# A change to a kernel

A Trainium2 kernel in raw Bass for eight cores. Each change is traced through the code before it is run; then its result is given, and at the end why.

## The inputs

From the reference program:

~~~python
kernel_name = 'mk_recurrent_d1_jaxref_1024_cfa0e4'
def setup_inputs(seed: int = 0):
    np.random.seed(seed)
    _w = jnp.asarray
    def _L0_attn_setup():
        import jax, jax.numpy as jnp
        import numpy as np
        N_HEADS = 16
        WINDOW = 128
        EPS = 1e-06
        NEG_INF = -1e+30
        def _l2norm(t):
            n = jnp.sqrt(jnp.sum(t * t, axis=-1, keepdims=True))
            return t / jnp.maximum(n, EPS)
        key = jax.random.key(seed)
        ks = jax.random.split(key, 5)
        B, T, D = (2, 2048, 1024)
        scale = 1.0 / np.sqrt(D)
        return {'x': jax.random.normal(ks[0], (B, T, D), dtype=jnp.float32), 'Wq': jax.random.normal(ks[1], (D, D), dtype=jnp.float32) * scale, 'Wk': jax.random.normal(ks[2], (D, D), dtype=jnp.float32) * scale, 'Wv': jax.random.normal(ks[3], (D, D), dtype=jnp.float32) * scale, 'Wo': jax.random.normal(ks[4], (D, D), dtype=jnp.float32) * scale}
    _L0_attn_in = _L0_attn_setup()
    def _L0_ffn_setup():
        import jax, jax.numpy as jnp
        import numpy as np
        DIM = 1024
        HIDDEN = 3072
        SCALE = 1.0 / 127.0
        def _dequant(w_int, dtype):
            return w_int.astype(dtype) * jnp.asarray(SCALE, dtype)
        key = jax.random.key(seed)
        k_x, k_g, k_u, k_d = jax.random.split(key, 4)
        x = jax.random.normal(k_x, (4, 2048, DIM), dtype=jnp.float32)
        w_gate = jax.random.randint(k_g, (HIDDEN, DIM), -127, 128, dtype=jnp.int32)
        w_up = jax.random.randint(k_u, (HIDDEN, DIM), -127, 128, dtype=jnp.int32)
        w_down = jax.random.randint(k_d, (DIM, HIDDEN), -127, 128, dtype=jnp.int32)
        return {'x': x, 'w_gate': w_gate, 'w_up': w_up, 'w_down': w_down}
    _L0_ffn_in = _L0_ffn_setup()
    _d = {
        "L0_attn_x": _L0_attn_in["x"],
        "L0_attn_Wq": _L0_attn_in["Wq"],
        "L0_attn_Wk": _L0_attn_in["Wk"],
        "L0_attn_Wv": _L0_attn_in["Wv"],
        "L0_attn_Wo": _L0_attn_in["Wo"],
        "L0_ffn_w_gate": _L0_ffn_in["w_gate"],
        "L0_ffn_w_up": _L0_ffn_in["w_up"],
        "L0_ffn_w_down": _L0_ffn_in["w_down"],
    }
    _x0 = _d["L0_attn_x"]
    _d["L0_attn_x"] = jax.random.normal(jax.random.fold_in(jax.random.key(seed), 1), (32, 2048, 1024), dtype=_x0.dtype)
    del _x0
    return _d
~~~

## The kernel

This version passes the check below. Parts that the changes do not touch are left out, as marked.

~~~python
import numpy as np
import ml_dtypes
import contextlib
import concourse.bass as bass
import concourse.mybir as mybir
from concourse.bass_utils import run_bass_kernel_spmd
F32 = mybir.dt.float32
BF16 = mybir.dt.bfloat16
I32 = mybir.dt.int32
AF = mybir.ActivationFunctionType
ALU = mybir.AluOpType
AX = mybir.AxisListType
B, T, D, H, HD, WIN, FF = 32, 2048, 1024, 16, 64, 128, 3072
NCORES = 8
SEQ_PER_CORE = B // NCORES
NT = 512
TILES_PER_SEQ = T // NT
NTILES = SEQ_PER_CORE * TILES_PER_SEQ
LAST = NTILES - 1
TCN = NT // 128
DCN = D // 128
HCN = FF // 128
EPS_LN = 1e-5
EPS_L2 = 1e-6
C127 = float(np.float32(1.0 / 127.0))
C127SQ = float(np.float32(1.0 / 16129.0))
ATTN_W = ("wq", "wk", "wv", "wo")
def _make_consts():
# ... lines 29 to 39 left out
    return eb.astype(ml_dtypes.bfloat16), np.eye(128, dtype=ml_dtypes.bfloat16)
def pj_n(kind, g, eh, tc):
    at = 4 * eh + tc
    if kind == "q":
        return 16 + 24 * g + at
    at += 8 * (kind == "v")
    return at if g == 0 else 16 + 24 * (g - 1) + 8 + at
def nu_n(kind, g, eh, tc):
    at = 4 * eh + tc
    if kind == "q":
        return 8 + 16 * g + at
    return at if g == 0 else 16 * g + at
def vu_n(g, eh, tc):
    return 8 * g + 4 * eh + tc
def kt_n(kind, g, tc):
    if kind == "q":
        return 4 + 8 * g + tc
    return tc if g == 0 else 8 * g + tc
def two_keys(g, qb):
    return qb < 3 or (g % TILES_PER_SEQ < 3 and g < LAST)
QK_N = {}
for _g in range(NTILES):
    for _qb in range(TCN):
        for _ci in range(2 if two_keys(_g, _qb) else 1):
            QK_N[_g, _qb, _ci] = len(QK_N)
QK_END = [QK_N[g, 3, 1 if two_keys(g, 3) else 0] + 1 for g in range(NTILES)]
def fill_counts(g):
    proj = [1, 2, 1, 1, 2, 1, 1, 1] if g < LAST else [1, 2, 1, 6]
    attn = [3 if two_keys(g, qb) else 2 for qb in range(TCN)]
    return proj, attn
def build_nc():
    nc = bass.Bass("TRN2", target_bir_lowering=False)
    x_in = nc.dram_tensor("x", [SEQ_PER_CORE, T, D], F32, kind="ExternalInput").ap()
    w_in = {}
    for nm, shp, dt in [("wq", [D, D], F32), ("wk", [D, D], F32),
# ... lines 75 to 77 left out
        w_in[nm] = nc.dram_tensor(nm, shp, dt, kind="ExternalInput").ap()
    eb_in = nc.dram_tensor("eb", [2, 128, H * 128], BF16, kind="ExternalInput").ap()
    id_in = nc.dram_tensor("ident", [128, 128], BF16, kind="ExternalInput").ap()
    out = nc.dram_tensor("out", [SEQ_PER_CORE, T, D], F32, kind="ExternalOutput").ap()
    wT = {nm: nc.dram_tensor(nm + "T_s", [2, 128, 4096], BF16, kind="Internal").ap()
          for nm in ATTN_W}
    for nm in ("wg", "wu", "wd"):
        wT[nm] = nc.dram_tensor(nm + "T_s", [24, 128, 1024], BF16, kind="Internal").ap()
    def x_rows(g):
        s1, j1 = divmod(g, TILES_PER_SEQ)
        return x_in[s1, NT * j1:NT * (j1 + 1), :].rearrange("(tc tp) d -> tp tc d", tp=128)
    def out_rows(g, tc):
        s1, j1 = divmod(g, TILES_PER_SEQ)
        r0 = NT * j1 + 128 * tc
        return out[s1, r0:r0 + 128, :]
    with contextlib.ExitStack() as stack:
        def sb(name, shape, dt):
            return stack.enter_context(nc.sbuf_tensor(name, shape, dt))
        def ps(name, shape, dt):
            return stack.enter_context(nc.psum_tensor(name, shape, dt))
        def mk(name):
            return stack.enter_context(nc.semaphore(name))
        XL = sb("XL", [128, 4096], F32)
        XE = sb("XE", [128, 4096], F32)
        XN = [sb(f"XN{i}", [128, 4096], BF16) for i in range(2)]
        TM = sb("TM", [128, 4096], BF16)
        QF = sb("QF", [128, 4096], BF16)
        KF = [sb(f"KF{i}", [128, 4096], BF16) for i in range(2)]
        VP = [sb(f"VP{i}", [128, 4160], BF16) for i in range(2)]
        PT = sb("PT", [128, 4096], BF16)
        SBS = sb("SBS", [128, 4096], BF16)
        HID = sb("HID", [128, 12288], BF16)
        GBUF = sb("GBUF", [128, 1024], F32)
        AOF = sb("AOF", [128, 1024], BF16)
        SQ = sb("SQ", [128, 1024], F32)
        TSC = sb("TSC", [128, 1024], BF16)
        EB = sb("EB", [128, 4096], BF16)
        IDT = sb("IDT", [128, 128], BF16)
        CST = sb("CST", [128, 4], F32)
        STAT = sb("STAT", [128, 256], F32)
        WA = [sb(f"WA{i}", [128, 4096], BF16) for i in range(3)]
        WGU = [sb(f"WGU{i}", [128, 3072], BF16) for i in range(3)]
        WD = [sb(f"WD{i}", [128, 2048], BF16) for i in range(2)]
        psA = ps("psA", [128, 2048], F32)
        psB = ps("psB", [128, 2048], F32)
        def st(c, w=1):
            return STAT[:, c:c + w]
        def bank(b):
            return (psA if b < 4 else psB)[:, 512 * (b % 4):512 * (b % 4) + 512]
        LNS4, LNSS4, LNM4, LNMSQ4, LNV4, LNR4, LNMR4 = (4 * i for i in range(7))
        RZ0 = 160
        def gu_slot(i):
            return WGU[(i % 9) // 3][:, 1024 * (i % 3):1024 * (i % 3) + 1024]
        def wd_slot(hc2):
            return (WD[0][:, :], WD[1][:, :], WA[2][:, 0:2048], WA[2][:, 2048:4096])[hc2 % 4]
        def pin_attn(i):
            return (WD[0][:, 0:1024], WD[1][:, 0:1024], QF[:, 0:1024], QF[:, 1024:2048],
                    QF[:, 2048:3072], QF[:, 3072:4096])[i % 6]
        def pin_wd(i):
            return (WGU[0][:, 0:1536], WGU[1][:, 0:1536], WGU[2][:, 0:1536],
                    PT[:, 0:1536], PT[:, 2048:3584])[i % 5]
        def pin_gu(i):
            i %= 8
            return (WD[i][:, 0:1024] if i < 2 else
                    HID[:, 1024 * (i - 2):1024 * (i - 1)])
        eb_ld, id_ld, x_ld, xe_ld = mk("eb_ld"), mk("id_ld"), mk("x_ld"), mk("xe_ld")
        pina_ld = [mk(f"pina_ld{i}") for i in range(6)]
        pinw_ld = [mk(f"pinw_ld{i}") for i in range(5)]
        ping_ld = [mk(f"ping_ld{i}") for i in range(8)]
        wa_ld = [mk(f"wa_ld{i}") for i in range(3)]
        gu_ld = [mk(f"gu_ld{i}") for i in range(9)]
        wd_ld = [mk(f"wd_ld{i}") for i in range(4)]
        wT_st = {(nm, eh): mk(f"{nm}{eh}T_st") for nm in ATTN_W for eh in range(2)}
        wd_st = mk("wd_st")
        gu_st = [mk(f"gu_st{i}") for i in range(3)]
        out_st = mk("out_st")
        pa_done, pw_done, pg_done = mk("pa_done"), mk("pw_done"), mk("pg_done")
        xt_done, pj_done, kt_done = mk("xt_done"), mk("pj_done"), mk("kt_done")
        qk_even = mk("qk_even")
        qk_done, av_done, at_done = mk("qk_done"), mk("av_done"), mk("at_done")
        wo_done, ga_done, up_done, dn_done = mk("wo_done"), mk("ga_done"), mk("up_done"), mk("dn_done")
        pa_ev, pw_ev, pg_ev = mk("pa_ev"), mk("pw_ev"), mk("pg_ev")
        lnst, lnsq, lnap = mk("lnst"), mk("lnsq"), mk("lnap")
        xn_ev, sq_done, rt_done, kt_ev, v_ev = (mk("xn_ev"), mk("sq_done"), mk("rt_done"),
                                               mk("kt_ev"), mk("v_ev"))
        ex_done, ao_ev, s_ev, sil_done, gs_done = (mk("ex_done"), mk("ao_ev"), mk("s_ev"),
                                                  mk("sil_done"), mk("gs_done"))
        cst_done, ones_done = mk("cst_done"), mk("ones_done")
        lnrc, lnad, red_done, nrm_step, nrm_done = (mk("lnrc"), mk("lnad"), mk("red_done"),
                                                   mk("nrm_step"), mk("nrm_done"))
        em_done, rz_done, an_done, hid_done = (mk("em_done"), mk("rz_done"), mk("an_done"),
                                              mk("hid_done"))
        sg_done, ax_done = mk("sg_done"), mk("ax_done")
        ln_step = mk("ln_step")
        def pe_program(t):
            holder = {}
            def take(b):
                if b in holder:
                    t.wait_ge(*holder.pop(b))
            def xn_transpose(g):
                for tc in range(TCN):
                    t.wait_ge(lnad, 4 * g + tc + 1)
                    take(tc)
                    bc = bank(tc).bitcast(BF16)
                    for dc in range(DCN):
                        i = t.transpose(bc[:, 128 * dc:128 * dc + 128],
                                        TM[:, 1024 * tc + 128 * dc:1024 * tc + 128 * dc + 128],
                                        IDT[:, :])
                    i.then_inc(xt_done, 1)
                    holder[tc] = (xn_ev, 4 * g + tc + 1)
            def project(kind, g, eh, slot, load_n):
                t.wait_ge(wa_ld[slot], 16 * load_n)
                for tc in range(TCN):
                    t.wait_ge(xn_ev, 4 * g + tc + 1)
                    take(tc)
                    for dc in range(DCN):
# ... lines 194 to 197 left out
                    i.then_inc(pj_done, 1)
                    holder[tc] = ((v_ev, vu_n(g, eh, tc) + 1) if kind == "v" else
                                  (nrm_done, nu_n(kind, g, eh, tc) + 1))
            def qk_transpose(kind, g):
                for tc in range(TCN):
                    t.wait_ge(nrm_done, nu_n(kind, g, 1, tc) + 1)
                    take(tc)
                    bc = bank(tc).bitcast(BF16)
                    for ec in range(DCN):
                        i = t.transpose(bc[:, 128 * ec:128 * ec + 128],
                                        TM[:, 1024 * tc + 128 * ec:1024 * tc + 128 * ec + 128],
                                        IDT[:, :])
                    i.then_inc(kt_done, 1)
                    holder[tc] = (kt_ev, kt_n(kind, g, tc) + 1)
            def ffn_unit(g, hc):
                f = HCN * g + hc
# ... lines 214 to 232 left out
            def prep_gu(n):
                for j in range(3):
                    i = 3 * n + j
                    t.wait_ge(ping_ld[i % 8], 16 * (i // 8 + 1))
                    take(4 + j)
                    bc = bank(4 + j).bitcast(BF16)
                    src = pin_gu(i)
                    for c in range(8):
                        m = t.transpose(bc[:, 128 * c:128 * c + 128],
                                        src[:, 128 * c:128 * c + 128], IDT[:, :])
                    m.then_inc(pg_done, 1)
                    holder[4 + j] = (pg_ev, i + 1)
            def attend(g, qb, fill):
                n_ci = 2 if two_keys(g, qb) else 1
                for ci in range(n_ci):
                    kc = qb + ci
                    kf, kcc = (KF[g % 2], kc) if kc < TCN else (KF[(g + 1) % 2], 0)
                    if ci == 0 and qb == 0:
                        t.wait_ge(kt_ev, kt_n("q", g, 3) + 1)
                    if kc == TCN:
                        t.wait_ge(kt_ev, kt_n("k", g + 1, 3) + 1)
                    for b in range(4):
                        take(b)
# ... lines 256 to 269 left out
                    fill(1)
                t.wait_ge(v_ev, vu_n(g, 1, 3) + 1)
                if qb + n_ci > TCN:
                    t.wait_ge(v_ev, vu_n(g + 1, 1, 3) + 1)
                for b in range(4):
                    t.wait_ge(em_done, 4 * QK_N[g, qb, n_ci - 1] + b + 1)
                    take(b)
                    for h in range(4 * b, 4 * b + 4):
                        for ci in range(n_ci):
                            kc = qb + ci
                            vp, vcc = (VP[g % 2], kc) if kc < TCN else (VP[(g + 1) % 2], 0)
                            i = t.matmul(psA[:, 128 * h:128 * h + 65],
                                         PT[:, 2048 * ci + 128 * h:2048 * ci + 128 * h + 128],
# ... lines 283 to 297 left out
                for half in range(2):
                    n = 8 * g + 2 * qb + half
                    if qb == 0:
                        t.wait_ge(wa_ld[1 + half], 16 * ((4 + half if g < LAST else 3) + 3 * g))
                    take(2 + half)
                    for ec in range(DCN):
# ... lines 304 to 308 left out
            def down(g):
                for b in range(8):
                    take(b)
                for hc2 in range(12):
# ... lines 313 to 316 left out
                    for j in range(2):
                        hc = 2 * hc2 + j
                        for tc in range(TCN):
                            for dh in range(2):
                                i = t.matmul(bank(2 * tc + dh),
# ... lines 322 to 346 left out
            for i in range(16):
# ... lines 348 to 358 left out
                holder[b0 + 1] = (pw_ev, i + 1)
            for g in range(NTILES):
                at = [0]
                def fill(n):
                    for _ in range(n):
                        if g == 0 and at[0] < 16:
                            prep_gu(at[0])
                        elif g > 0 and at[0] < HCN:
                            ffn_unit(g, at[0])
                        at[0] += 1
# ... lines 369 to 374 left out
                fill(proj[2])
                if g < LAST:
                    project("k", g + 1, 0, 2, 3 + 3 * g)
                    fill(proj[3])
# ... lines 379 to 386 left out
                else:
                    fill(proj[3])
                for qb in range(TCN):
                    attend(g, qb, fill)
                if g == 0:
                    fill(16 - at[0])
                    for hc in range(HCN):
                        ffn_unit(0, hc)
                else:
                    fill(HCN - at[0])
                if g + 2 < NTILES:
                    xn_transpose(g + 2)
                down(g)
        def act_program(a):
            def ln_stats(g, tc):
                if tc == 0:
                    a.wait_ge(x_ld, 16 * (g + 1))
                xsl = XL[:, 1024 * tc:1024 * tc + 1024]
                if g > 2 and tc == 0:
                    a.wait_ge(ax_done, 4 * (g - 2))
                if g > 0 and tc == 0:
                    a.wait_ge(ln_step, 6 * g)
                a.activation(GBUF[:, :], xsl, AF.Copy, accum_out=st(LNS4 + tc)).then_inc(lnst, 1)
                a.wait_ge(lnst, 8 * g + 2 * tc + 1)
                a.activation(GBUF[:, :], xsl, AF.Square, accum_out=st(LNSS4 + tc)).then_inc(lnst, 1)
                a.wait_ge(lnst, 8 * g + 2 * tc + 2)
            def ln_root(g):
                a.wait_ge(ln_step, 6 * g + 5)
                if g > 0:
                    a.wait_ge(lnap, 4 * g)
                a.activation(st(LNR4, 4), st(LNV4, 4), AF.Sqrt).then_inc(lnsq, 1)
            def ln_apply(g):
                a.wait_ge(lnrc, g + 1)
                for tc in range(TCN):
                    if g == 1:
                        a.wait_ge(xt_done, tc + 1)
                    elif g > 1:
                        a.wait_ge(at_done, 4 * (g - 2) + tc + 1)
                    a.activation(TM[:, 1024 * tc:1024 * tc + 1024],
                                 XL[:, 1024 * tc:1024 * tc + 1024], AF.Copy,
                                 scale=st(LNR4 + tc)).then_inc(lnap, 1)
            def xn_evict(g):
                for tc in range(TCN):
                    a.wait_ge(xt_done, 4 * g + tc + 1)
                    a.copy(XN[g % 2][:, :].rearrange("p (dc t) -> p dc t", dc=DCN)
                           [:, :, 128 * tc:128 * tc + 128],
                           bank(tc).bitcast(BF16).rearrange("p (dc t) -> p dc t", dc=DCN)
                           ).then_inc(xn_ev, 1)
            def norm_half(kind, g, eh):
                for tc in range(TCN):
                    u = nu_n(kind, g, eh, tc)
                    r = 2 * tc + eh
                    sqo = 512 * (tc % 2)
                    a.wait_ge(pj_done, pj_n(kind, g, eh, tc) + 1)
                    if u > 1:
                        a.wait_ge(red_done, u - 1)
                    a.activation(SQ[:, sqo:sqo + 512], bank(tc), AF.Square).then_inc(sq_done, 1)
                    a.wait_ge(red_done, u + 1)
                    a.activation(st(40 + 16 * r, 8), st(32 + 16 * r, 8), AF.Sqrt
                                 ).then_inc(rt_done, 1)
            def qk_evict(kind, g):
                dst = QF if kind == "q" else KF[g % 2]
                for tc in range(TCN):
                    a.wait_ge(kt_done, kt_n(kind, g, tc) + 1)
                    if kind == "q" and g > 0 and tc == 0:
                        a.wait_ge(qk_done, QK_END[g - 1])
                    a.copy(dst[:, :].rearrange("p (ec t) -> p ec t", ec=DCN)
                           [:, :, 128 * tc:128 * tc + 128],
                           bank(tc).bitcast(BF16).rearrange("p (ec t) -> p ec t", ec=DCN)
                           ).then_inc(kt_ev, 1)
            def v_evict(g, eh):
                for tc in range(TCN):
                    a.wait_ge(pj_done, pj_n("v", g, eh, tc) + 1)
                    if g < 2 and eh == 0 and tc == 0:
                        a.wait_ge(ones_done, g + 1)
                    if g > 1 and eh == 0 and tc == 0:
                        a.wait_ge(av_done, 16 * (g - 1))
                    a.copy(VP[g % 2][:, :].rearrange("p (kc h c) -> p kc h c", kc=4, c=65)
                           [:, tc, 8 * eh:8 * eh + 8, 0:64],
                           bank(tc).rearrange("p (h c) -> p h c", h=8)).then_inc(v_ev, 1)
            def ffn_unit(g, hc):
                f = HCN * g + hc
                o = 512 * (hc % 2)
                a.wait_ge(ga_done, f + 1)
                if f > 1:
                    a.wait_ge(hid_done, f - 1)
                a.activation(TSC[:, o:o + 512], bank(4 + hc % 2), AF.Silu, scale=CST[:, 1:2]
                             ).then_inc(sil_done, 1)
            def prep_gu(n):
                stg = WGU[(16 + n) % 3]
                if n > 2:
                    a.wait_ge(gu_st[(16 + n) % 3], 48 * (n // 3))
                for j in range(3):
                    a.wait_ge(pg_done, 3 * n + j + 1)
                    a.copy(stg[:, :].rearrange("p (dc q) -> p dc q", q=384)
                           [:, :, 128 * j:128 * j + 128],
                           bank(4 + j).bitcast(BF16).rearrange("p (dc q) -> p dc q", dc=8)
                           ).then_inc(pg_ev, 1)
            def attend(g, qb, fill):
                n_ci = 2 if two_keys(g, qb) else 1
                for ci in range(n_ci):
                    n = QK_N[g, qb, ci]
                    if n > 0:
                        a.wait_ge(ex_done, 4 * n)
                    a.activation(st(200), CST[:, 0:1], AF.Exp)
                    a.wait_ge(qk_done, n + 1)
                    for b in range(4):
                        if 4 * g + qb > 0:
                            a.wait_ge(av_done, 4 * (4 * g + qb - 1) + b + 1)
                        o = 2048 * ci + 512 * b
                        a.activation(PT[:, o:o + 512], bank(b), AF.Exp).then_inc(ex_done, 1)
                    fill(1)
                fill(1)
                a.wait_ge(at_done, 4 * g + qb + 1)
                if 4 * g + qb > 0:
                    a.wait_ge(wo_done, 2 * (4 * g + qb))
                a.copy(AOF[:, :], bank(0).bitcast(BF16)).then_inc(ao_ev, 1)
                for half in range(2):
                    a.wait_ge(wo_done, 8 * g + 2 * qb + half + 1)
                    if g > 0:
                        a.wait_ge(sg_done, 4 * (g - 1) + qb + 1)
                    o = 1024 * qb + 512 * half
                    a.copy(SBS[:, o:o + 512], bank(2 + half)).then_inc(s_ev, 1)
            a.wait_ge(cst_done, 4)
            for g in range(2):
                for tc in range(TCN):
                    ln_stats(g, tc)
                ln_root(g)
                ln_apply(g)
                xn_evict(g)
            for i in range(32):
                j, r = divmod(i, 4)
                a.wait_ge(pa_done, i + 1)
                if j > 2 and r == 0:
                    a.wait_ge(wT_st[ATTN_W[(j - 3) // 2], (j - 3) % 2], 16)
                a.copy(WA[j % 3][:, :].rearrange("p (dc q) -> p dc q", q=512)
                       [:, :, 128 * r:128 * r + 128],
                       bank(r).bitcast(BF16).rearrange("p (dc q) -> p dc q", dc=8)
                       ).then_inc(pa_ev, 1)
            norm_half("k", 0, 0)
            norm_half("k", 0, 1)
            qk_evict("k", 0)
            v_evict(0, 0)
# ... lines 530 to 540 left out
            for g in range(NTILES):
                at = [0]
                def fill(n):
                    for _ in range(n):
                        if g == 0 and at[0] < 16:
                            prep_gu(at[0])
                        elif g > 0 and at[0] < HCN:
                            ffn_unit(g, at[0])
                        at[0] += 1
                proj, _attn = fill_counts(g)
                norm_half("q", g, 0)
                fill(proj[0])
                norm_half("q", g, 1)
                fill(proj[1])
                qk_evict("q", g)
                fill(proj[2])
                if g + 2 < NTILES:
                    ln_stats(g + 2, 0)
                    ln_stats(g + 2, 1)
                if g < LAST:
                    norm_half("k", g + 1, 0)
                    fill(proj[3])
                    norm_half("k", g + 1, 1)
                    fill(proj[4])
                    qk_evict("k", g + 1)
                    fill(proj[5])
                    v_evict(g + 1, 0)
                    fill(proj[6])
                    v_evict(g + 1, 1)
                    fill(proj[7])
                else:
                    fill(proj[3])
                if g + 2 < NTILES:
                    ln_stats(g + 2, 2)
                    ln_stats(g + 2, 3)
                    ln_root(g + 2)
                for qb in range(TCN):
                    attend(g, qb, fill)
                if g + 2 < NTILES:
                    ln_apply(g + 2)
                if g == 0:
                    fill(16 - at[0])
                    for hc in range(HCN):
                        ffn_unit(0, hc)
                else:
                    fill(HCN - at[0])
                if g + 2 < NTILES:
                    xn_evict(g + 2)
                a.wait_ge(dn_done, 12 * g + 12)
                for tc in range(TCN):
                    if 4 * g + tc > 0:
                        a.wait_ge(ax_done, 4 * g + tc)
                    for hh in range(2):
                        a.activation(GBUF[:, 512 * hh:512 * hh + 512], bank(2 * tc + hh),
                                     AF.Silu, scale=CST[:, 2:3]).then_inc(gs_done, 1)
        def dve_program(v):
            step = [0]
            def ln_recip(g):
                v.wait_ge(lnsq, g + 1)
                v.reciprocal(st(LNR4, 4), st(LNR4, 4)).then_inc(lnrc, 1)
            def ln_add(g):
                v.wait_ge(ln_step, 6 * g + 6)
                for tc in range(TCN):
                    v.wait_ge(lnap, 4 * g + tc + 1)
                    v.tensor_tensor(TM[:, 1024 * tc:1024 * tc + 1024],
                                    TM[:, 1024 * tc:1024 * tc + 1024],
                                    st(LNMR4 + tc).broadcast_to([128, 1024]), ALU.add
                                    ).then_inc(lnad, 1)
            def norm_half(kind, g, eh):
                for tc in range(TCN):
                    u = nu_n(kind, g, eh, tc)
                    r = 2 * tc + eh
                    ss, n8 = st(32 + 16 * r, 8), st(40 + 16 * r, 8)
                    sqo = 512 * (tc % 2)
                    v.wait_ge(sq_done, u + 1)
                    v.tensor_reduce(ss.rearrange("p (h u) -> p h u", u=1),
                                    SQ[:, sqo:sqo + 512].rearrange("p (h c) -> p h c", h=8),
                                    AX.X, ALU.add).then_inc(red_done, 1)
                    v.wait_ge(rt_done, u + 1)
                    v.tensor_scalar_max(n8, n8, EPS_L2).then_inc(nrm_step, 1)
                    step[0] += 1
                    v.wait_ge(nrm_step, step[0])
                    v.reciprocal(n8, n8).then_inc(nrm_step, 1)
                    step[0] += 1
                    v.wait_ge(nrm_step, step[0])
                    if kind == "k" and g == 0:
                        v.wait_ge(xt_done, 4 + tc + 1)
                    elif kind == "k":
                        v.wait_ge(kt_done, kt_n("q", g - 1, tc) + 1)
                    elif g == 0:
                        v.wait_ge(kt_done, kt_n("k", 0, tc) + 1)
                    elif g < LAST:
                        v.wait_ge(xt_done, 4 * (g + 1) + tc + 1)
                    else:
                        v.wait_ge(at_done, 4 * (g - 1) + tc + 1)
                    o = 1024 * tc + 512 * eh
                    v.tensor_tensor(TM[:, o:o + 512].rearrange("p (h c) -> p h c", h=8),
                                    bank(tc).rearrange("p (h c) -> p h c", h=8),
                                    n8.unsqueeze(2).broadcast_to([128, 8, 64]), ALU.mult
                                    ).then_inc(nrm_done, 1)
            def ffn_unit(g, hc):
                f = HCN * g + hc
                o = 512 * (hc % 2)
                v.wait_ge(up_done, f + 1)
                v.wait_ge(sil_done, f + 1)
                if g > 0:
                    v.wait_ge(dn_done, 12 * (g - 1) + hc // 2 + 1)
                v.tensor_tensor(HID[:, 512 * hc:512 * hc + 512], bank(6 + hc % 2),
                                TSC[:, o:o + 512], ALU.mult).then_inc(hid_done, 1)
            def attend(g, qb, fill):
                n_ci = 2 if two_keys(g, qb) else 1
                a_n = 4 * g + qb
                for ci in range(n_ci):
                    n = QK_N[g, qb, ci]
                    for b in range(4):
                        o = 2048 * ci + 512 * b
                        v.wait_ge(ex_done, 4 * n + b + 1)
                        v.tensor_tensor(PT[:, o:o + 512], PT[:, o:o + 512], EB[:, o:o + 512],
                                        ALU.mult).then_inc(em_done, 1)
                    fill(1)
                v.wait_ge(av_done, 4 * a_n + 4)
                rz = st(RZ0, 16)
                if a_n > 0:
                    v.wait_ge(an_done, a_n)
                v.reciprocal(rz.rearrange("p (h u) -> p h u", u=1),
                             psA[:, :].rearrange("p (h c) -> p h c", h=16)[:, :, 64:65]
                             ).then_inc(rz_done, 1)
                v.wait_ge(rz_done, a_n + 1)
                if g < LAST:
                    v.wait_ge(kt_done, kt_n("k", g + 1, qb) + 1)
                else:
                    v.wait_ge(kt_done, kt_n("q", g, qb) + 1)
                v.tensor_tensor(TM[:, 1024 * qb:1024 * qb + 1024].rearrange(
                                    "p (h c) -> p h c", h=16),
                                psA[:, :].rearrange("p (h c) -> p h c", h=16)[:, :, 0:64],
                                rz.unsqueeze(2).broadcast_to([128, 16, 64]), ALU.mult
                                ).then_inc(an_done, 1)
                fill(1)
            v.memset(CST[:, 0:1], EPS_LN).then_inc(cst_done, 1)
            v.memset(CST[:, 1:2], C127).then_inc(cst_done, 1)
            v.memset(CST[:, 2:3], C127SQ).then_inc(cst_done, 1)
            v.memset(CST[:, 3:4], -0.5).then_inc(cst_done, 1)
            for i in range(2):
                v.memset(VP[i][:, :].rearrange("p (kc h c) -> p kc h c", kc=4, c=65)
                         [:, :, :, 64:65], 1.0).then_inc(ones_done, 1)
            for g in range(2):
                ln_recip(g)
                ln_add(g)
            norm_half("k", 0, 0)
            norm_half("k", 0, 1)
            v.wait_ge(eb_ld, 16)
            for g in range(NTILES):
                at = [0]
                def fill(n):
                    for _ in range(n):
                        if g > 0 and at[0] < HCN:
                            ffn_unit(g, at[0])
                        at[0] += 1
                proj, _attn = fill_counts(g)
                norm_half("q", g, 0)
                fill(proj[0])
                norm_half("q", g, 1)
                fill(proj[1])
                fill(proj[2])
                if g < LAST:
                    norm_half("k", g + 1, 0)
                    fill(proj[3])
                    norm_half("k", g + 1, 1)
                    fill(proj[4] + proj[5] + proj[6] + proj[7])
                else:
                    fill(proj[3])
                if g + 2 < NTILES:
                    ln_recip(g + 2)
                for qb in range(TCN):
                    attend(g, qb, fill)
                if g + 2 < NTILES:
                    ln_add(g + 2)
                if g == 0:
                    v.wait_ge(pg_done, 48)
                    v.wait_ge(wd_st, 16 * 24)
                    for hc in range(HCN):
                        ffn_unit(0, hc)
                else:
                    fill(HCN - at[0])
                for tc in range(TCN):
                    n = 4 * g + tc
                    v.wait_ge(gs_done, 2 * n + 2)
# ... lines 728 to 736 left out
        def sp_program(s):
            def load_wa(nm, eh, slot):
                s.dma_start(WA[slot][:, :], wT[nm][eh]).then_inc(wa_ld[slot], 16)
            def load_gu(g, hc):
                f = HCN * g + hc
                if 2 * f >= 9:
                    i = 2 * f - 9
                    s.wait_ge(up_done if i % 2 else ga_done, i // 2 + 1)
                s.dma_start(gu_slot(2 * f), wT["wg"][hc]).then_inc(gu_ld[2 * f % 9], 16)
                if 2 * f + 1 >= 9:
                    i = 2 * f + 1 - 9
                    s.wait_ge(up_done if i % 2 else ga_done, i // 2 + 1)
                s.dma_start(gu_slot(2 * f + 1), wT["wu"][hc]).then_inc(gu_ld[(2 * f + 1) % 9], 16)
            def load_wd(g, hc2):
                d = 12 * g + hc2
                if hc2 in (2, 3):
                    s.wait_ge(wo_done, 8 * g + 8)
                elif d >= 4:
                    s.wait_ge(dn_done, d - 3)
                else:
                    s.wait_ge(pg_done, 48)
                s.dma_start(wd_slot(hc2).rearrange("p (i q) -> p i q", i=2),
                            wT["wd"][2 * hc2:2 * hc2 + 2].rearrange("i p q -> p i q")
                            ).then_inc(wd_ld[hc2 % 4], 16)
            def prep_gu(n):
                q8, nm = n // 2, ("wg", "wu")[n % 2]
                s.wait_ge(pg_ev, 3 * n + 3)
                stg = WGU[(16 + n) % 3]
                for j in range(3):
                    s.dma_start(wT[nm][3 * q8 + j].rearrange("p (dc e) -> p dc e", dc=8),
                                stg[:, :].rearrange("p (dc j e) -> p j dc e", j=3, e=128)[:, j]
                                ).then_inc(gu_st[(16 + n) % 3], 16)
# ... lines 769 to 771 left out
            for j in range(8):
                nm, eh = ATTN_W[j // 2], j % 2
                s.wait_ge(pa_ev, 4 * j + 4)
                s.dma_start(wT[nm][eh], WA[j % 3][:, :]).then_inc(wT_st[nm, eh], 16)
            for nm in ATTN_W:
                s.wait_ge(wT_st[nm, 0], 16)
# ... lines 778 to 791 left out
            load_wa("wq", 1, 1)
            for g in range(NTILES):
                at = [0]
                def fill(n):
                    for _ in range(n):
                        if g == 0 and at[0] < 16:
                            prep_gu(at[0])
                        elif g > 0 and at[0] + 2 < HCN:
                            load_gu(g, at[0] + 2)
                        at[0] += 1
# ... lines 802 to 805 left out
                fill(proj[0] + proj[1] + proj[2])
                if g < LAST:
                    if g == 0:
                        s.wait_ge(pj_done, pj_n("v", 0, 1, 3) + 1)
# ... lines 810 to 832 left out
                fill(sum(attn))
                if g < LAST:
                    s.wait_ge(wo_done, 8 * g + 7)
                    load_wa("wq", 1, 1)
# ... lines 837 to 840 left out
                    for hc in range(HCN):
                        load_gu(0, hc)
                else:
                    fill(HCN - at[0])
                if g == 0:
                    s.wait_ge(wd_st, 16 * 24)
                for hc2 in range(12):
                    load_wd(g, hc2)
        def gp_program(gp):
            def load_x(g):
                if g > 0:
                    gp.wait_ge(lnap, 4 * g)
                gp.dma_start(XL[:, :].rearrange("p (tc d) -> p tc d", tc=TCN), x_rows(g)
                             ).then_inc(x_ld, 16)
            def ln_mean_var(g):
                gp.wait_ge(lnst, 8 * g + 8)
                n = 6 * g
                gp.tensor_scalar_mul(st(LNM4, 4), st(LNS4, 4), -1.0 / D).then_inc(ln_step, 1)
                gp.wait_ge(ln_step, n + 1)
                gp.tensor_mul(st(LNMSQ4, 4), st(LNM4, 4), st(LNM4, 4)).then_inc(ln_step, 1)
                gp.wait_ge(ln_step, n + 2)
                gp.tensor_scalar_mul(st(LNV4, 4), st(LNSS4, 4), 1.0 / D).then_inc(ln_step, 1)
                gp.wait_ge(ln_step, n + 3)
                gp.tensor_sub(st(LNV4, 4), st(LNV4, 4), st(LNMSQ4, 4)).then_inc(ln_step, 1)
                gp.wait_ge(ln_step, n + 4)
                gp.tensor_scalar_add(st(LNV4, 4), st(LNV4, 4), EPS_LN).then_inc(ln_step, 1)
            def ln_shift(g):
                gp.wait_ge(lnrc, g + 1)
                if g > 0:
                    gp.wait_ge(lnad, 4 * g)
                gp.tensor_mul(st(LNMR4, 4), st(LNM4, 4), st(LNR4, 4)).then_inc(ln_step, 1)
            load_x(0)
            for g in range(2):
                ln_mean_var(g)
                ln_shift(g)
                load_x(g + 1)
            for i in range(32):
                j, r = divmod(i, 4)
                if i >= 6:
                    gp.wait_ge(pa_done, i - 5)
                r0 = 512 * (j % 2) + 128 * r
                gp.dma_start(pin_attn(i), w_in[ATTN_W[j // 2]][r0:r0 + 128, :]
                             ).then_inc(pina_ld[i % 6], 16)
            for i in range(16):
                half, r = divmod(i, 8)
                if i >= 5:
                    gp.wait_ge(pw_done, i - 4)
                gp.dma_start(pin_wd(i), w_in["wd"][128 * r:128 * r + 128,
                                                   1536 * half:1536 * half + 1536]
                             ).then_inc(pinw_ld[i % 5], 16)
            for g in range(NTILES):
                if g > 0:
                    gp.wait_ge(out_st, 64 * g)
                gp.dma_start(XE[:, :].rearrange("p (tc d) -> p tc d", tc=TCN), x_rows(g)
                             ).then_inc(xe_ld, 16)
                if g == 0:
                    for i in range(48):
                        n, j = divmod(i, 3)
                        q8, nm = n // 2, ("wg", "wu")[n % 2]
                        if i == 0:
                            gp.wait_ge(pa_done, 32)
                        if i == 2:
                            gp.wait_ge(wd_st, 16 * 24)
                        if i >= 8:
                            gp.wait_ge(pg_done, i - 7)
                        gp.dma_start(pin_gu(i), w_in[nm][384 * q8 + 128 * j:
                                                         384 * q8 + 128 * j + 128, :]
                                     ).then_inc(ping_ld[i % 8], 16)
                        if i == 29:
                            ln_mean_var(2)
                            ln_shift(2)
                elif g + 2 < NTILES:
                    ln_mean_var(g + 2)
                    ln_shift(g + 2)
                if g + 3 < NTILES:
                    load_x(g + 3)
                for tc in range(TCN):
                    gp.wait_ge(ax_done, 4 * g + tc + 1)
                    gp.dma_start(out_rows(g, tc), XE[:, 1024 * tc:1024 * tc + 1024]
                                 ).then_inc(out_st, 16)
            gp.wait_ge(out_st, 64 * NTILES)
        with nc.Block() as block:
            @block.tensor
            def _(t):
                pe_program(t)
            @block.scalar
            def _(a):
                act_program(a)
            @block.vector
            def _(v):
                dve_program(v)
            @block.sync
            def _(s):
                sp_program(s)
            @block.gpsimd
            def _(gp):
                gp_program(gp)
    return nc
_EB_NP, _ID_NP = None, None
def kernel(**inputs):
    global _EB_NP, _ID_NP
    if _EB_NP is None:
        _EB_NP, _ID_NP = _make_consts()
# ... lines 944 to 963 left out
~~~

## The check

Each version is built for the chip and then run in the instruction-level simulator with its race detector on. The run must end, and the outputs must be finite and agree with the reference within bounds. A version can fail by a data race, a semaphore race, a deadlock, NaN or inf, wrong values, a read of memory that it has not written, or a refusal by the build. The simulator fills memory that was never written with NaN and refuses most reads of bytes that still belong to an earlier tile.

## Change 1, to the kernel above

~~~diff
--- before.py
+++ after.py
@@ -115,6 +115,7 @@
         IDT = sb("IDT", [128, 128], BF16)
         CST = sb("CST", [128, 4], F32)
         STAT = sb("STAT", [128, 256], F32)
+        HALF = sb("HALF", [128, 8], F32)
         WA = [sb(f"WA{i}", [128, 4096], BF16) for i in range(3)]
         WGU = [sb(f"WGU{i}", [128, 3072], BF16) for i in range(3)]
         WD = [sb(f"WD{i}", [128, 2048], BF16) for i in range(2)]
@@ -157,18 +158,16 @@
         qk_done, av_done, at_done = mk("qk_done"), mk("av_done"), mk("at_done")
         wo_done, ga_done, up_done, dn_done = mk("wo_done"), mk("ga_done"), mk("up_done"), mk("dn_done")
         pa_ev, pw_ev, pg_ev = mk("pa_ev"), mk("pw_ev"), mk("pg_ev")
-        lnst, lnsq, lnap = mk("lnst"), mk("lnsq"), mk("lnap")
-        xn_ev, sq_done, rt_done, kt_ev, v_ev = (mk("xn_ev"), mk("sq_done"), mk("rt_done"),
-                                               mk("kt_ev"), mk("v_ev"))
+        lnst, lnap = mk("lnst"), mk("lnap")
+        xn_ev, sq_done, kt_ev, v_ev = mk("xn_ev"), mk("sq_done"), mk("kt_ev"), mk("v_ev")
         ex_done, ao_ev, s_ev, sil_done, gs_done = (mk("ex_done"), mk("ao_ev"), mk("s_ev"),
                                                   mk("sil_done"), mk("gs_done"))
         cst_done, ones_done = mk("cst_done"), mk("ones_done")
-        lnrc, lnad, red_done, nrm_step, nrm_done = (mk("lnrc"), mk("lnad"), mk("red_done"),
-                                                   mk("nrm_step"), mk("nrm_done"))
+        lnad, red_done, nrm_done = mk("lnad"), mk("red_done"), mk("nrm_done")
         em_done, rz_done, an_done, hid_done = (mk("em_done"), mk("rz_done"), mk("an_done"),
                                               mk("hid_done"))
         sg_done, ax_done = mk("sg_done"), mk("ax_done")
-        ln_step = mk("ln_step")
+        ln_step, rt_done = mk("ln_step"), mk("rt_done")
         def pe_program(t):
             holder = {}
             def take(b):
@@ -405,18 +404,13 @@
                 if g > 2 and tc == 0:
                     a.wait_ge(ax_done, 4 * (g - 2))
                 if g > 0 and tc == 0:
-                    a.wait_ge(ln_step, 6 * g)
+                    a.wait_ge(ln_step, 7 * g)
                 a.activation(GBUF[:, :], xsl, AF.Copy, accum_out=st(LNS4 + tc)).then_inc(lnst, 1)
                 a.wait_ge(lnst, 8 * g + 2 * tc + 1)
                 a.activation(GBUF[:, :], xsl, AF.Square, accum_out=st(LNSS4 + tc)).then_inc(lnst, 1)
                 a.wait_ge(lnst, 8 * g + 2 * tc + 2)
-            def ln_root(g):
-                a.wait_ge(ln_step, 6 * g + 5)
-                if g > 0:
-                    a.wait_ge(lnap, 4 * g)
-                a.activation(st(LNR4, 4), st(LNV4, 4), AF.Sqrt).then_inc(lnsq, 1)
             def ln_apply(g):
-                a.wait_ge(lnrc, g + 1)
+                a.wait_ge(ln_step, 7 * g + 7)
                 for tc in range(TCN):
                     if g == 1:
                         a.wait_ge(xt_done, tc + 1)
@@ -441,9 +435,6 @@
                     if u > 1:
                         a.wait_ge(red_done, u - 1)
                     a.activation(SQ[:, sqo:sqo + 512], bank(tc), AF.Square).then_inc(sq_done, 1)
-                    a.wait_ge(red_done, u + 1)
-                    a.activation(st(40 + 16 * r, 8), st(32 + 16 * r, 8), AF.Sqrt
-                                 ).then_inc(rt_done, 1)
             def qk_evict(kind, g):
                 dst = QF if kind == "q" else KF[g % 2]
                 for tc in range(TCN):
@@ -511,7 +502,6 @@
             for g in range(2):
                 for tc in range(TCN):
                     ln_stats(g, tc)
-                ln_root(g)
                 ln_apply(g)
                 xn_evict(g)
             for i in range(32):
@@ -573,7 +563,6 @@
                 if g + 2 < NTILES:
                     ln_stats(g + 2, 2)
                     ln_stats(g + 2, 3)
-                    ln_root(g + 2)
                 for qb in range(TCN):
                     attend(g, qb, fill)
                 if g + 2 < NTILES:
@@ -594,12 +583,8 @@
                         a.activation(GBUF[:, 512 * hh:512 * hh + 512], bank(2 * tc + hh),
                                      AF.Silu, scale=CST[:, 2:3]).then_inc(gs_done, 1)
         def dve_program(v):
-            step = [0]
-            def ln_recip(g):
-                v.wait_ge(lnsq, g + 1)
-                v.reciprocal(st(LNR4, 4), st(LNR4, 4)).then_inc(lnrc, 1)
             def ln_add(g):
-                v.wait_ge(ln_step, 6 * g + 6)
+                v.wait_ge(ln_step, 7 * g + 7)
                 for tc in range(TCN):
                     v.wait_ge(lnap, 4 * g + tc + 1)
                     v.tensor_tensor(TM[:, 1024 * tc:1024 * tc + 1024],
@@ -616,13 +601,7 @@
                     v.tensor_reduce(ss.rearrange("p (h u) -> p h u", u=1),
                                     SQ[:, sqo:sqo + 512].rearrange("p (h c) -> p h c", h=8),
                                     AX.X, ALU.add).then_inc(red_done, 1)
-                    v.wait_ge(rt_done, u + 1)
-                    v.tensor_scalar_max(n8, n8, EPS_L2).then_inc(nrm_step, 1)
-                    step[0] += 1
-                    v.wait_ge(nrm_step, step[0])
-                    v.reciprocal(n8, n8).then_inc(nrm_step, 1)
-                    step[0] += 1
-                    v.wait_ge(nrm_step, step[0])
+                    v.wait_ge(rt_done, 2 * u + 2)
                     if kind == "k" and g == 0:
                         v.wait_ge(xt_done, 4 + tc + 1)
                     elif kind == "k":
@@ -680,11 +659,11 @@
             v.memset(CST[:, 1:2], C127).then_inc(cst_done, 1)
             v.memset(CST[:, 2:3], C127SQ).then_inc(cst_done, 1)
             v.memset(CST[:, 3:4], -0.5).then_inc(cst_done, 1)
+            v.memset(HALF[:, :], -0.5).then_inc(cst_done, 1)
             for i in range(2):
                 v.memset(VP[i][:, :].rearrange("p (kc h c) -> p kc h c", kc=4, c=65)
                          [:, :, :, 64:65], 1.0).then_inc(ones_done, 1)
             for g in range(2):
-                ln_recip(g)
                 ln_add(g)
             norm_half("k", 0, 0)
             norm_half("k", 0, 1)
@@ -709,8 +688,6 @@
                     fill(proj[4] + proj[5] + proj[6] + proj[7])
                 else:
                     fill(proj[3])
-                if g + 2 < NTILES:
-                    ln_recip(g + 2)
                 for qb in range(TCN):
                     attend(g, qb, fill)
                 if g + 2 < NTILES:
@@ -852,9 +829,9 @@
                     gp.wait_ge(lnap, 4 * g)
                 gp.dma_start(XL[:, :].rearrange("p (tc d) -> p tc d", tc=TCN), x_rows(g)
                              ).then_inc(x_ld, 16)
-            def ln_mean_var(g):
+            def ln_scale_shift(g):
                 gp.wait_ge(lnst, 8 * g + 8)
-                n = 6 * g
+                n = 7 * g
                 gp.tensor_scalar_mul(st(LNM4, 4), st(LNS4, 4), -1.0 / D).then_inc(ln_step, 1)
                 gp.wait_ge(ln_step, n + 1)
                 gp.tensor_mul(st(LNMSQ4, 4), st(LNM4, 4), st(LNM4, 4)).then_inc(ln_step, 1)
@@ -864,15 +841,29 @@
                 gp.tensor_sub(st(LNV4, 4), st(LNV4, 4), st(LNMSQ4, 4)).then_inc(ln_step, 1)
                 gp.wait_ge(ln_step, n + 4)
                 gp.tensor_scalar_add(st(LNV4, 4), st(LNV4, 4), EPS_LN).then_inc(ln_step, 1)
-            def ln_shift(g):
-                gp.wait_ge(lnrc, g + 1)
+                gp.wait_ge(ln_step, n + 5)
                 if g > 0:
+                    gp.wait_ge(lnap, 4 * g)
                     gp.wait_ge(lnad, 4 * g)
+                gp.tensor_tensor(st(LNR4, 4), st(LNV4, 4), HALF[:, 0:4], ALU.pow
+                                 ).then_inc(ln_step, 1)
+                gp.wait_ge(ln_step, n + 6)
                 gp.tensor_mul(st(LNMR4, 4), st(LNM4, 4), st(LNR4, 4)).then_inc(ln_step, 1)
+            def norm_half(kind, g, eh):
+                for tc in range(TCN):
+                    u = nu_n(kind, g, eh, tc)
+                    r = 2 * tc + eh
+                    ss, n8 = st(32 + 16 * r, 8), st(40 + 16 * r, 8)
+                    gp.wait_ge(red_done, u + 1)
+                    if u > 7:
+                        gp.wait_ge(nrm_done, u - 7)
+                    gp.tensor_scalar_max(n8, ss, EPS_L2 * EPS_L2).then_inc(rt_done, 1)
+                    gp.wait_ge(rt_done, 2 * u + 1)
+                    gp.tensor_tensor(n8, n8, HALF[:, :], ALU.pow).then_inc(rt_done, 1)
+            gp.wait_ge(cst_done, 5)
             load_x(0)
             for g in range(2):
-                ln_mean_var(g)
-                ln_shift(g)
+                ln_scale_shift(g)
                 load_x(g + 1)
             for i in range(32):
                 j, r = divmod(i, 4)
@@ -881,6 +872,8 @@
                 r0 = 512 * (j % 2) + 128 * r
                 gp.dma_start(pin_attn(i), w_in[ATTN_W[j // 2]][r0:r0 + 128, :]
                              ).then_inc(pina_ld[i % 6], 16)
+            norm_half("k", 0, 0)
+            norm_half("k", 0, 1)
             for i in range(16):
                 half, r = divmod(i, 8)
                 if i >= 5:
@@ -906,12 +899,24 @@
                         gp.dma_start(pin_gu(i), w_in[nm][384 * q8 + 128 * j:
                                                          384 * q8 + 128 * j + 128, :]
                                      ).then_inc(ping_ld[i % 8], 16)
+                        if i == 2:
+                            norm_half("q", 0, 0)
+                        if i == 8:
+                            norm_half("q", 0, 1)
+                        if i == 14:
+                            norm_half("k", 1, 0)
+                        if i == 20:
+                            norm_half("k", 1, 1)
                         if i == 29:
-                            ln_mean_var(2)
-                            ln_shift(2)
-                elif g + 2 < NTILES:
-                    ln_mean_var(g + 2)
-                    ln_shift(g + 2)
+                            ln_scale_shift(2)
+                else:
+                    norm_half("q", g, 0)
+                    norm_half("q", g, 1)
+                    if g < LAST:
+                        norm_half("k", g + 1, 0)
+                        norm_half("k", g + 1, 1)
+                    if g + 2 < NTILES:
+                        ln_scale_shift(g + 2)
                 if g + 3 < NTILES:
                     load_x(g + 3)
                 for tc in range(TCN):
~~~

### Trace

1. Hunks in order.
 - `HALF` is a new `[128, 8]` F32 SBUF tensor.
 - Semaphores `lnsq`, `lnrc` and `nrm_step` go; `rt_done` moves to another line.
 - `ln_stats` waits `7 * g`; `ln_root` goes; `ln_apply` waits `ln_step` at 7g+7.
 - ACT `norm_half` loses `red_done` u+1 and the Sqrt into `st(40 + 16 * r, 8)`.
 - DVE loses `ln_recip`, the max and the reciprocal. `ln_add` waits 7g+7 and `norm_half` waits `rt_done` 2u+2.
 - DVE gains a memset of `HALF`, the fifth `cst_done`.
 - GpSimd gains a pow in `ln_scale_shift` and its own `norm_half` (max and pow on STAT). It waits `cst_done` 5.
 - The new calls sit before the `pin_wd` loads, at i = 2, 8, 14, 20 of the `pin_gu` loop, and in tiles g > 0.

2. Space. Bytes per partition:
 - XL, XE, XN: 49152. TM, QF, KF: 32768, giving 81920. VP 16640 gives 98560. PT and SBS give 114944.
 - HID gives 139520. GBUF, AOF, SQ, TSC and EB (20480) give 160000. IDT, CST, STAT (1296) give 161296.
 - WA 24576, WGU 18432, WD 8192 give 212496.
 
 `HALF` adds 32: 212528, or 212544 with CST padded to 32. The Trainium skill's SBUF page gives about 208 KiB usable, 212992. It fits with a few hundred bytes left.

3. Operands. All GpSimd operands (`ss`, `n8`, `LNV4`, `LNR4`, `HALF`) are SBUF, F32, partition start 0, shapes 8 by 8 or 4 by 4, so no PSUM access arises. `tensor_tensor(..., ALU.pow)` on GpSimd: the Trainium skill does not say which ALU operations that engine takes, so this remains a residual build risk. The values: `max(ss, 1e-12)` to the power -0.5 equals 1/max(sqrt(ss), 1e-6), and (var+eps)^-0.5 replaces Sqrt and reciprocal. The mathematics matches and the base is positive.

4. Who writes `HALF` before its first read? `v.memset(HALF[:, :], -0.5).then_inc(cst_done, 1)` is the fifth increment on the DVE's in-order queue, and `gp.wait_ge(cst_done, 5)` heads the GpSimd program. ACT's wait at 4 needs CST only, covered by the first four. Those memsets wait for nothing.

5. `ln_step` count. Five old increments, the pow and the final mul make 7. Waits n+1 to n+6 separate every dependent GpSimd pair, and mul makes n+7. For g=0 the total is 7, g=1 14, g=15 112. `ln_apply(1)` and `ln_add(1)` wait 14. `ln_stats(g)` at tc=0 waits 7g, so ACT cannot overwrite `LNS4` early. The next `LNM4` write sits behind `lnst` 8g+8, which itself follows `ln_step` 7g, so the old mul has read it.

6. Overwrites of `LNR4` and `LNMR4`. The pow for g waits `lnap` 4g and `lnad` 4g. Earlier ACT scale reads and DVE shift reads are therefore complete. The removed `lnrc` carried ordering of `LNR4` to ACT and GpSimd; `ln_step` 7g+7 and n+6 now carry both.

7. `norm_half` numbering. k0 is u=0..7, q0 8..15, k1 16..23, q1 24..31, and q15 is 248..255. GpSimd calls run k0, q0, k1, q1, k2 and so on, the same order as ACT and DVE. For u=8: max waits `red_done` 9 and `nrm_done` 1, increments `rt_done` to 17; the wait is 17; pow makes 18; DVE waits 18.

8. Can max(u+1) raise `rt_done` while pow(u) is pending? max(u+1) needs `red_done` u+2; that reduce comes after DVE's wait for `rt_done` 2u+2 in DVE order. At that moment only max(u) and pow(u) can have raised it. No other increment can meet the wait.

9. STAT reuse. u%8 = 4eh+tc selects r = 2tc+eh uniquely, so a slot returns at u+8. `ss`: reduce(u+8) lies after DVE's wait for pow(u), hence after max(u) read it. `n8`: max(u) waits `nrm_done` u-7, so the multiply of u-8 has finished reading; pow(u-8) finished before that multiply. Highest column is 159, below `RZ0` 160.

10. ACT runs ahead now. Is SQ safe? The slot is u%2 and Square(u) waits `red_done` u-1, meaning reduce(u-2) is complete. In PSUM, DVE's multiply of bank tc follows `sq_done` through reduce and `rt_done`, while a later Square is in another bank. PE refills bank tc only after `nrm_done`, so Square(u) has ended. ACT's following `qk_evict` and `v_evict` carry `kt_done` and `pj_done` waits of their own.

11. Deadlock at the start. GpSimd holds `pin_wd` back until k0 is normalised. Lines of the PE and SP prologues are left out, but ACT runs `norm_half("k", 0, ...)` and `v_evict(0, 0)` before its left-out part, and the printed end of the PE's 16-trip loop sets a `pw_ev` holder just before the tile loop. In that prologue the k0 norm needs `pj_done`, XN and weights already loaded; nothing printed ties it to `pinw_ld`. GpSimd's `pin_attn` loads are all issued before. No cycle appears.

12. Tile 0 interleave, with PE fills 1, 2, 1, 1, 2, 1, 1, 1.
 - After i=2: q eh0 precedes prep 0; it needs no gate/up load.
 - Load 8 waits `pg_done` 1, from prep 0. After it, q eh1 needs at most prep 0 (i 0..2).
 - Load 14 waits 7, the first of prep 2 (i=6). After it, k1 eh0 follows preps 1 to 3, i up to 11, all issued. ACT's `ln_stats(2, 0)` before it needs `x_ld` 48 and `ln_step` 14, both supplied by the prologue.
 - Load 20 waits 13, prep 4. After it, k1 eh1 follows prep 4, i up to 14.
 - Load 29 waits 22, prep 7. `ln_scale_shift(2)` needs `lnst` 24, after prep 9, i up to 29, issued.
 
 No wait asks for a load placed behind it.

13. Middle tile, g=7. GpSimd waits `out_st` 448, then issues XE and normalises q7, k8, then computes LN 9. DVE reaches q7 only after tile 6's final work, which the earlier `xe_ld` served. The FFN fills between depend on SP loads, PE and ACT. `ln_stats(9)` needs `load_x(9)`, issued in tile 6 before its output stores. At g=15 both sides do q only; g=14 does k15 and no LN.

14. Weighing. Counts, reuse and the interleave all close. The riskiest new access is the `n8` overwrite by max(u), closed by `gp.wait_ge(nrm_done, u - 7)`; the remaining doubt is acceptance of pow on GpSimd. The forecast is a pass.

Verdict before the run: it passes the check (chance of passing: 86 in 100).

### Result

The version passed the check. It also gave the right result on a Trainium2 chip.

## Why change 1 passed

A near version deadlocked:

~~~text
DeadlockException: Deadlock detected!
simulate(): machine quiescent with 5 timeline(s) still parked — deadlock:
  Core 0: DVE waits for PL, PL waits for PE, PE waits for DVE.
  Core 0: DVE is stuck at I-30691 (EventSemaphore, just before kernel.py:616): rt_done (Sem192) is 0 and must be >= 2. PL I-37731 (TensorScalarPtr, kernel.py:860) would add 1, but comes 23 instructions after I-37708, where PL is stuck; 511 more instructions would add to it.
[cut]
~~~

From that version to this one:

~~~diff
--- before.py
+++ after.py
@@ -873,4 +873,6 @@
                 gp.dma_start(pin_attn(i), w_in[ATTN_W[j // 2]][r0:r0 + 128, :]
                              ).then_inc(pina_ld[i % 6], 16)
+            norm_half("k", 0, 0)
+            norm_half("k", 0, 1)
             for i in range(16):
                 half, r = divmod(i, 8)
@@ -880,6 +882,4 @@
                                                    1536 * half:1536 * half + 1536]
                              ).then_inc(pinw_ld[i % 5], 16)
-            norm_half("k", 0, 0)
-            norm_half("k", 0, 1)
             for g in range(NTILES):
                 if g > 0:
~~~

GpSimd now computes the k norm factors, so its queue order became part of the start-up chain. The `pin_wd` loop runs `gp.wait_ge(pw_done, i - 4)` from i = 5, and the lines that raise `pw_done` are left out, but the message has PL waiting for PE. This version places `norm_half("k", 0, 0)` and `norm_half("k", 0, 1)` before that loop, so GpSimd raises `rt_done` before it waits on PE there.

The near version had the two calls after the loop. Its DVE stopped with `rt_done` 0 against 2, at `v.wait_ge(rt_done, 2 * u + 2)` with u = 0. The message puts the first max 23 instructions after the one holding PL. Counting from the wait at i = 5: 11 wait and load pairs make 22 instructions, then the `red_done` wait, then the max at offset 23. So PL was held at the wait for i = 5, `pw_done` >= 1; a later wait of the loop would leave fewer than 23. PE was waiting for DVE, likely on `nrm_done` from the k0 multiply; those PE lines are left out.

The rule comes from the code and the message: a queue must issue what another engine needs before its own wait on work that follows that engine. In the earlier kernel ACT and DVE did this step themselves, so the loop's place did not matter. `HALF` is guarded by `gp.wait_ge(cst_done, 5)`, and reuse of `n8` by `gp.wait_ge(nrm_done, u - 7)`.

The trace in hindsight. The forecast was right. Step 11 decided it: it named the hold of `pin_wd` behind k0 and found no cycle, and the near version shows the opposite order closes one. Step 11 rested on left-out PE and SP prologue lines, and step 12 took PE's place for each fill from ACT's printed order; the run bears out both. The result also settles the doubt of step 3, that `ALU.pow` might be refused on GpSimd, and shows that the tensors summed in step 2 fit. The chip run gave the right result as well.

To carry over. When a step of a dependency chain moves onto a queue that also issues loads, check that the step is placed before any load whose wait needs an engine that is itself waiting on that step.
